# A change to a kernel

A Trainium2 kernel in raw Bass. Each change is traced through the code before it is run; then its result is given, and at the end why.

## The inputs

From the reference program:

~~~python
kernel_name = 'mk_vit_tower_cls_d1_tok_img256_r4_2c8682'
~~~

The reference program's inputs, by name, type and shape:

~~~text
x: float32 [16, 64, 56, 56]
cls_tok: float32 [1, 1, 64]
L0_tok_W1: float32 [576, 64]
L0_tok_b1: float32 [64]
L0_tok_W2: float32 [64, 576]
L0_tok_b2: float32 [576]
L0_tok_W3: float32 [576, 64]
L0_tok_b3: float32 [64]
L0_attn_A_diag: float32 [64]
L0_attn_B: float32 [64, 64, 2]
L0_attn_C: float32 [64, 64, 2]
L0_attn_D: float32 [64]
L0_attn_dt: float32 [64]
L0_ffn_W_gat: float32 [64, 16]
L0_ffn_att_src: float32 [4, 4]
L0_ffn_att_dst: float32 [4, 4]
L0_ffn_b_gat: float32 [16]
L0_ffn_ln_gamma: float32 [16]
L0_ffn_ln_beta: float32 [16]
L0_ffn_W1: float32 [4, 64, 128]
L0_ffn_b1: float32 [4, 128]
L0_ffn_W2: float32 [4, 128, 64]
L0_ffn_b2: float32 [4, 64]
L0_ffn_edge_index: int32 [2, 262144]
~~~

## The kernel

This version passes the check below. Parts that the changes do not touch are left out, as marked.

~~~python
import concourse.bass as bass
from concourse import mybir
from contextlib import ExitStack
f32 = mybir.dt.float32
i32 = mybir.dt.int32
bf16 = mybir.dt.bfloat16
ALU = mybir.AluOpType
ACT = mybir.ActivationFunctionType
AX = mybir.AxisListType
IMAGES, CH, SIDE = 16, 64, 56
TOKENS = SIDE * SIDE
SEQ = TOKENS + 1
NODES = IMAGES * SEQ
ROWS = 8
CHUNK = ROWS * SIDE
# ... lines 16 to 19 left out
FOLD = 4
FP = CHUNK // FOLD
HEADS, EXPERTS = 4, 4
HE = HEADS * EXPERTS
HIDDEN = 128
TW = HE + 2 * HEADS
# ... lines 26 to 28 left out
EDGES = 262144
P = 128
COLS = EDGES // P
HALF = COLS // 2
# ... lines 33 to 36 left out
SAMPLES = COLS // SAMPLE
# ... lines 38 to 41 left out
TAP_PAIRS = 4
# ... lines 43 to 53 left out
GRAPH_STEPS = 19
EMPTY = 4
TURNS = list(range(GRAPH_STEPS)) + [None] * EMPTY + list(range(GRAPH_STEPS, NSTEP)) + [None] * 4
# ... lines 57 to 64 left out
TILES_AFTER = [sorted(stored_after(j) - (stored_after(j - 1) if j else set())) for j in range(GRAPH_STEPS)]
# ... lines 66 to 74 left out
SC = 128
SIZES = [SC] * (COLS // SC - 1) + [112, 16]
SCHUNKS = len(SIZES)
FROM = [sum(SIZES[:k]) for k in range(SCHUNKS)]
assert sum(SIZES) == COLS
# ... lines 80 to 87 left out
PAIRS = OUT_PAIRS + GRAPH_PAIRS
GK = 89
GATE_BATCHES = [GRAPH_NODES, GRAPH_NODES + P * GK, NODES - P * GK]
NODE_BATCHES = [(0, 24), (24, 56), (56, 88), (88, 112), (112, 128)]
# ... lines 92 to 104 stand in the diff
RAW_AT = 26
PSUM_FROM = GRAPH_STEPS + 4
EARLY_STEPS = 17
SCAN_AFTER_TURN = {31: 0, 37: 1, 43: 2, 49: 3, 54: 4, 59: 5, 63: 6}
SCAN_AFTER_PAIR = {4: 7, 14: 8, 24: 9, 35: 10, 44: 11}
GROUP = 4
def turn_source(phase, back):
    src = 0
    for n in range(phase):
        src = 1 - src ^ n % 2
    return 1 - src ^ phase % 2 if back else src
SORTED_IN = 1 - turn_source(6, 1)
def wait(eng, sem, value):
    if value > 0:
        eng.wait_ge(sem, value)
def build(nc, x, cls_tok, tokW1, tokb1, tokW2, tokb2, tokW3, tokb3, A_diag, Bmat, Cmat, Dvec, dtv,
# ... lines 121 to 124 left out
    table = nc.dram_tensor("table", [NODES, TW], f32, kind="Internal").ap()
# ... lines 126 to 131 left out
    with ctx:
# ... lines 133 to 173 left out
        ns = sb("ns", [P, COLS])
        src_i = sb("src_i", [P, COLS], i32)
        ring_all = sb("ring", [P, 2 * SC * TW + COLS])
        ring = [ring_all[:, n * SC * TW:(n + 1) * SC * TW].rearrange("p (a b) -> p a b", b=TW) for n in range(2)]
        assert RW == TW
# ... lines 179 to 195 left out
        arow = sb("arow", [P, TW])
# ... lines 197 to 201 left out
        none = sb("none", [1, RW])
        keys = [ring_all[:, (2 + n) * COLS:(3 + n) * COLS] for n in range(2)]
        dst_in = ns[:, :].bitcast(i32)
        dst_i = early_i[:, 0:COLS].bitcast(i32)
# ... lines 206 to 213 stand in the diff
        ARENA = 28056
        arena = sb("arena", [P, ARENA])
        at = [0]
        def carve(shape, dt=f32, pool=arena, limit=ARENA):
# ... lines 218 to 233 left out
        key = early_words[:, 0:COLS]
# ... lines 235 to 237 left out
        iota_b = early([P], bf16)
        smp_i = early([2, SAMPLES], i32)
        smp = early([2, SAMPLES], bf16)
# ... lines 241 to 256 left out
        t_out = [carve([FOLD, 2 * TW]) for n in range(2)]
# ... lines 258 to 277 left out
        nrow_at = [last_ring * SC * TW + n * NB * RW for n in range(2)]
        nrow = [ring_all[:, n0:n0 + NB * RW].rearrange("p (a b) -> p a b", b=RW) for n0 in nrow_at]
# ... lines 280 to 293 left out
        gated_y = yb + [t.rearrange("p (j e c) -> p j e c", j=FF, e=EXPERTS) for t in ycopy] + \
            [t.rearrange("p t n -> p (t n)").rearrange("p (j e c) -> p j e c", j=FF, e=EXPERTS) for t in yT]
        GATED = len(gated_y)
        ps = ctx.enter_context(nc.psum_tensor("ps", [P, 8 * NT]))
# ... lines 298 to 306 stand in the diff
            raw0 raw1 gath00 gath01 gath10 gath11 scan_used res_st0 res_st1 ex_in ex_done
            ends_ready endsT_done cin_ready exT_in exT_done cin_done fix_in fix_ex fix_exd fixed_ready fixed_st
            expert_in th_in g_sq g_std g_e g_ex gt_ready gt_st ffx0 ffx1 ff0 ff1 out0 out1 hid_done hh_done s_done yT_done
            y_done2 y_read y_copied yst0 yst1 yo_done rows_in nrow00 nrow01 nrow10 nrow11 node_used w_in w_ex
            yin0 yin1 yin2 yin3 yin4 yin5 yin6 yin7 yb_read
            halves_gated halves_summed halves_out""".split()
        S = {n: sem(n) for n in names}
        xin = [S[f"x{n}"] for n in range(SLOTS)]
        own_in = [S["own_in0"], S["own_in1"]]
        tm_st = [S["tm_st0"], S["tm_st1"]]
        raws = [S["raw0"], S["raw1"]]
        gath = [[S["gath00"], S["gath01"]], [S["gath10"], S["gath11"]]]
        search = [S["search0"], S["search1"]]
        scattered = [S["scattered0"], S["scattered1"]]
# ... lines 321 to 331 left out
        partial_v = partial[0:EDGES, :].rearrange("(p c) w -> p (c w)", c=COLS)
        adst_v = adst_d[0:EDGES, :].rearrange("(p c) w -> p (c w)", c=COLS)
# ... lines 334 to 342 left out
        def stage(turn, lag):
# ... lines 344 to 346 left out
        def node_of(j, z):
            image, c = LANES[z][j]
            return image * SEQ + 1 + c * CHUNK
# ... lines 350 to 369 left out
        def _(sp):
            d = sp.dma_start
            d(dst_in, edges[1, :].rearrange("(p t) -> p t", t=COLS)).then_inc(S["edges_in"], 16)
            d(src_i[:, :], edges[0, :].rearrange("(p t) -> p t", t=COLS)).then_inc(S["edges_in"], 16)
            n = [0]
            def w(dst, src):
                n[0] += 1
                sp.dma_start(dst, src, allow_slow_non_contiguous=True).then_inc(S["weights_in"], 16)
# ... lines 378 to 398 left out
            sp.wait_ge(S["consts"], 1)
            rows = slice(TAP_PAIRS * P, TAP_PAIRS * P + CH)
# ... lines 401 to 408 left out
            def load_rows(s):
                for z in range(2):
# ... lines 411 to 413 left out
                    rows = slice(at_row, at_row + r1 - r0)
# ... lines 415 to 418 left out
                    right = slice(1, SIDE)
                    d(va[0:CH, rows, 1:1 + SIDE], src).then_inc(done, 16)
                    d(va[CH:P, rows, 0:SIDE], src).then_inc(done, 16)
# ... lines 422 to 430 left out
            sp.wait_ge(S["pads_zero"], 1)
            for s in range(SLOTS):
                load_rows(s)
            d(adst_v.rearrange("p (a b) -> p a b", b=P), zero_f.unsqueeze(1).broadcast_to([P, COLS * HEADS // P, P]))\
                .then_inc(S["zeroed"], 16)
            d(partial[EDGES:NO_EDGES, :], zero_f[:, 0:RW]).then_inc(S["zeroed"], 16)
            sp.wait_ge(S["cls_sb"], 8)
            for dst, s in ((table.rearrange("(b s) w -> b s w", s=SEQ)[:, 0, :], t_out[0][0:IMAGES, 0, 0:TW]),
                           (h_tok.rearrange("(b s) w -> b s w", s=SEQ)[:, 0, :], h_out[0][0:IMAGES, 0, 0:CH]),
                           (xnT.rearrange("c (b s) -> c b s", s=SEQ)[:, :, 0:1], xn[0][0:CH, 0:IMAGES].unsqueeze(2))):
                d(dst, s, allow_slow_non_contiguous=True).then_inc(S["cls_st"], 16)
            def store_step(j):
                q = j % 2
                sp.wait_ge(S["tmH_out"], j + 1)
# ... lines 445 to 452 stand in the diff
            def search_moves(s):
                if s == SEARCH_AT:
                    sp.wait_ge(S["starts_ready"], 1)
                    d(starts_d[0:GRAPH_NODES, :].rearrange("(p k) w -> p (k w)", p=P), found_i)\
                        .then_inc(S["starts_st"], 16)
                    d(starts_d[GRAPH_NODES:GRAPH_NODES + 1, :], ends_i[0:1, 0:1]).then_inc(S["starts_st"], 16)
                    sp.wait_ge(S["starts_st"], 32)
                    d(ends_i[:, :].rearrange("p (m j) -> p m j", j=FF), starts_d[1:GRAPH_NODES + 1, :]
                      .rearrange("(m p j) w -> p m (j w)", p=P, j=FF)).then_inc(S["ends_in"], 16)
                    d(starts_i.rearrange("p (m j) -> p m j", j=FF), starts_d[0:GRAPH_NODES, :]
                      .rearrange("(m p j) w -> p m (j w)", p=P, j=FF)).then_inc(S["ends_in"], 16)
            def load_own(j):
                q = j % 2
                sp.wait_ge(tm_st[q], 96 * (j // 2 + 1))
                if j >= 2:
                    wait(sp, own_in[q], own_count(j - 2))
                for k0, k1 in spans(TILES_AFTER[j]):
                    d(own_a[:, k0:k1, :], table[k0 * P:k1 * P, HE + HEADS:TW].rearrange("(k p) w -> p k w", p=P))\
                        .then_inc(own_in[q], 16)
            def load_raw(k):
                cols = slice(FROM[k] * HEADS, (FROM[k] + SIZES[k]) * HEADS)
                d(raw[k % 2][:, 0:SIZES[k], :].rearrange("p a b -> p (a b)"), adst_v[:, cols]).then_inc(raws[k % 2], 16)
            def scan_moves(k):
                sp.wait_ge(S["scan_used"], k + 1)
# ... lines 477 to 480 left out
            sp.wait_ge(S["cls_st"], 48)
            for turn, s in enumerate(TURNS):
                if s == SORT_AT:
                    sp.wait_ge(S["sorted_part"], 16)
                    d(keys_d.rearrange("(p a) b -> p (a b)", a=SAMPLES), keys[SORTED_IN]).then_inc(S["keys_st"], 16)
                j = stage(turn, 4)
                if j is not None:
                    store_step(j)
                if j is not None and 0 < j < GRAPH_STEPS:
# ... lines 490 to 496 stand in the diff
                search_moves(s)
                if s == RAW_AT:
                    for done in scattered:
                        sp.wait_ge(done, 16 * P // 2)
                    load_raw(0)
                    load_raw(1)
                if turn in SCAN_AFTER_TURN:
                    scan_moves(SCAN_AFTER_TURN[turn])
            for q in range(2):
                sp.wait_ge(tm_st[q], 96 * (NSTEP // 2))
            sp.sem_inc(S["front_over"], 1)
            sp.wait_ge(S["front_over"], FRONT_OVER)
# ... lines 509 to 513 left out
            for n, g0 in enumerate(GATE_BATCHES):
                if n:
                    sp.wait_ge(S["gt_st"], 16 * n)
                d(th, table[g0:g0 + P * GK, 0:HE].rearrange("(p k) w -> p k w", k=GK)).then_inc(S["th_in"], 16)
                sp.wait_ge(S["gt_ready"], n + 1)
                d(gates[g0:g0 + P * GK, :].rearrange("(p k) w -> p k w", k=GK), g1[:, 0:GK, :]).then_inc(S["gt_st"], 16)
            sp.wait_ge(S["gt_st"], 16 * len(GATE_BATCHES))
# ... lines 521 to 530 left out
            def store_out(k):
                n0 = pair_node(k)
                if k < OUT_PAIRS:
                    sp.wait_ge(S["yo_done"], 2 * k + 2)
                else:
                    sp.wait_ge(S["halves_out"], 2 * (k - OUT_PAIRS) + 2)
# ... lines 537 to 541 left out
            for k in range(PAIRS):
                if k + 2 < PAIRS:
                    sp.wait_ge(S["hid_done"], EXPERTS * (k + 1))
                    load_x(k + 2)
                if k < OUT_PAIRS:
                    if k == OUT_PAIRS - 1:
                        sp.wait_ge(ost[k % 2 ^ 1], 16 * (k // 2 + k % 2))
# ... lines 549 to 551 left out
                else:
                    for z in range(2):
                        hidx = 2 * (k - OUT_PAIRS) + z
                        sp.wait_ge(S["y_copied"], hidx + 1)
# ... lines 556 to 558 left out
            for z in range(2):
                sp.wait_ge(yst[z], 16 * GRAPH_PAIRS)
# ... lines 561 to 566 left out
            sp.wait_ge(res_st[1 - last_ring], 16 * len(SIZES[1 - last_ring::2]))
# ... lines 568 to 570 left out
            for m in range(GRAPH_PAIRS):
                for z in range(2):
                    hidx = 2 * m + z
                    if hidx + BACK < 2 * GRAPH_PAIRS:
                        sp.wait_ge(S["yb_read"], hidx + 1)
# ... lines 576 to 581 left out
            for q in range(2):
                sp.wait_ge(ost[q], 16 * (PAIRS // 2))
        @block.gpsimd
        def _(pool):
# ... lines 586 to 624 left out
            g.nop().then_inc(S["consts"], 1)
# ... lines 626 to 631 left out
            g.nop().then_inc(S["pads_zero"], 1)
# ... lines 633 to 654 left out
            pool.wait_ge(S["keys_st"], 16)
            pool.wait_ge(S["search_ready"], 1)
# ... lines 657 to 660 left out
            pool.wait_ge(S["place_ready"], 1)
            pool.wait_ge(S["zeroed"], 32)
# ... lines 663 to 666 left out
            for j in range(EARLY_STEPS):
                wait(pool, own_in[j % 2], own_count(j))
# ... lines 669 to 671 left out
            pool.wait_ge(S["rows_ready"], 1)
            g.indirect_dma_start(out=arow[:, :], out_offset=None, in_=table[0:GRAPH_NODES, :],
                                 in_offset=off(ap=idx[:, 0:1], axis=0)).then_inc(S["arow_in"], 16)
            for k in range(SCHUNKS):
                if k == 1:
                    for j in range(EARLY_STEPS, GRAPH_STEPS):
                        wait(pool, own_in[j % 2], own_count(j))
# ... lines 679 to 695 left out
            for n, (j0, j1) in enumerate(NODE_BATCHES):
                if n >= 2:
                    pool.wait_ge(S["node_used"], n - 1)
                for j in range(j0, j1):
# ... lines 700 to 703 left out
        def _(pe):
            mm = nc.tensor.matmul
# ... lines 706 to 708 left out
            lo = slice(0, CH)
            mm(bank(4)[lo, 0:N], center[lo, lo], hT[0][lo, 0:N], start=True, stop=True).then_inc(S["cls_ps"], 1)
            pe.wait_ge(S["cls_sb"], 1)
            mm(bank(5)[lo, 0:N], mean[lo, lo], sq1[lo, 0:N], start=True, stop=True).then_inc(S["cls_ps"], 1)
            pe.wait_ge(S["cls_sb"], 2)
            mm(bank(6)[:, 0:N], b_sb[lo, :], u[0][lo, 0:N], start=True, stop=True).then_inc(S["cls_ps"], 1)
            pe.wait_ge(S["cls_sb"], 3)
            mm(bank(7)[lo, 0:N], c_sb[:, :], y[0][:, 0:N], start=True, stop=True).then_inc(S["cls_ps"], 1)
            pe.wait_ge(S["cls_sb"], 4)
            mm(bank(4)[lo, 0:N], center[lo, lo], h2[0][lo, 0:N], start=True, stop=True).then_inc(S["cls_ps"], 1)
            pe.wait_ge(S["cls_sb"], 5)
            mm(bank(5)[lo, 0:N], mean[lo, lo], sq2[lo, 0:N], start=True, stop=True).then_inc(S["cls_ps"], 1)
            pe.wait_ge(S["cls_sb"], 6)
            mm(bank(6)[0:N, 0:TW], xn[0][lo, 0:N], wproj[lo, :], start=True, stop=True)
            mm(bank(6)[0:N, 128:128 + CH], h2[0][lo, 0:N], ident[lo, lo], start=True, stop=True)\
                .then_inc(S["cls_ps"], 1)
            def busy(b, n):
                for i in range(n):
                    mm(bank(b)[:, 0:BUSY_COLS], ident[:, :], w2[:, 0:BUSY_COLS], start=True, stop=True)
            def sort_turns():
                pe.wait_ge(S["h1_done"], SORT_AT + 1)
                pe.wait_ge(S["gate_done"], TILES * SORT_AT)
                pe.wait_ge(S["hT_done"], SORT_AT)
                pe.wait_ge(S["fin_read"], SORT_AT - 1)
                pe.wait_ge(S["xn_done"], SORT_AT - 3)
                pe.wait_ge(S["tmH_out"], SORT_AT - 4)
# ... lines 735 to 753 stand in the diff
                mm(bank(2)[:, 0:1], above, incl[:, P - 1:P], start=True, stop=True).then_inc(S["rowbase_done"], 1)
                busy(4, BUSY_ROWS)
                pe.wait_ge(S["prev_ready"], 1)
                mm(bank(0)[:, 0:1], shift, dst_f[:, COLS - 1:COLS], start=True, stop=True).then_inc(S["prev_done"], 1)
                pe.wait_ge(S["search_ready"], 1)
                pe.wait_ge(S["prev_read"], 1)
            def first_of_next_row(s):
                pe.wait_ge(S["starts_found"], 1)
                pe.wait_ge(S["hT_done"], s)
                mm(bank(4)[:, P:P + 1], below, start_f[:, 0:1], start=True, stop=True).then_inc(S["shifted"], 1)
            def turn_places():
                pe.wait_ge(S["place_f_ready"], 1)
                mm(bank(4)[:, 0:P], start_f, ident[:, :], is_transpose=True).then_inc(S["place_turned"], 1)
            def conv(s, turned):
                pe.wait_ge(xin[s % SLOTS], x_count(s))
                wait(pe, S["tmH_out"], turned)
                o = bank(0)[:, 0:CHUNK]
                for i in range(TAP_PAIRS):
                    for z in range(2):
                        mm(o[lower_upper(z), :], w1[:, i, :], tap_view(s, 2 * i + z), start=i == 0, stop=False,
                           skip_group_check=True)
                mm(o, w1s[:, :], tap_view(s, LAST_TILE), start=False, stop=True, skip_group_check=True)\
                    .then_inc(S["conv_done"], 1)
            def gate_pair(s, i):
                if i == 0:
                    pe.wait_ge(S["h1_done"], s + 1)
                wait(pe, S["prod_done"] if s >= PSUM_FROM else S["gate_done"], TILES * s + 2 * i - 1)
                for z in range(2):
                    mm(bank(1 + (2 * i + z) % 3)[:, 0:CHUNK], w2[lower_upper(z), i * P:(i + 1) * P],
                       h1[lower_upper(z), :], start=True, stop=True).then_inc(S["g_ps"], 1)
            def gate_last(s):
                pe.wait_ge(S["prod_done"] if s >= PSUM_FROM else S["gate_done"], TILES * s + LAST_TILE - 2)
                mm(bank(1 + LAST_TILE % 3)[:, 0:CHUNK], w2s[:, :], h1, start=True, stop=True).then_inc(S["g_ps"], 1)
            def project_pair(s, i, normed):
                if i == 0:
                    wait(pe, S["hT_done"], s)
                    wait(pe, S["ln2_done"], normed)
# ... lines 791 to 799 left out
            for turn, s in enumerate(TURNS):
# ... lines 801 to 806 left out
                if j3 is not None:
                    wait(pe, S["h1_done"], min(first + 1, NSTEP))
# ... lines 809 to 820 left out
                if j0 is not None:
                    pe.wait_ge(S["hT_done"], j0 + 1)
                    wait(pe, S["fin_read"], j0)
# ... lines 824 to 829 left out
                if j2 is not None:
                    pe.wait_ge(S["y_done"], j2 + 1)
                    wait(pe, S["tmX_out"], j2)
# ... lines 833 to 839 left out
                if j0 is not None:
                    pe.wait_ge(S["sq_done"], j0 + 1)
                    mm(bank(7)[:, 0:CHUNK], mean[:, :], sq1, start=True, stop=True).then_inc(S["var_done"], 1)
# ... lines 843 to 850 left out
                if j2 is not None:
                    pe.wait_ge(S["sq2_done"], j2 + 1)
                    wait(pe, S["hT_done"], first)
                    if s == SEARCH_AT:
                        pe.wait_ge(S["place_ready"], 1)
                    mm(bank(4)[:, 0:CHUNK], mean[:, :], sq2, start=True, stop=True).then_inc(S["var2_done"], 1)
# ... lines 857 to 869 left out
            nc.tensor.nop().then_inc(S["front_over"], 1)
# ... lines 871 to 873 left out
            def hidden(k, ee):
# ... lines 875 to 877 left out
                wait(pe, S["hh_done"], EXPERTS * k + ee - 1)
# ... lines 879 to 882 left out
            def second(k, z):
                if z == 0:
                    pe.wait_ge(S["hh_done"], EXPERTS * k + EXPERTS)
                wait(pe, S["yT_done"], 2 * k + z)
# ... lines 887 to 891 left out
            def turn(k, z):
                pe.wait_ge(S["yT_done"], 2 * k + z + 1)
                wait(pe, S["y_read"], 2 * k + z)
# ... lines 895 to 923 left out
            mm(tp[:, VW:2 * VW], vcT[:, 0:P], ident[0:VW, 0:VW], start=True, stop=True).then_inc(S["cin_done"], 1)
            for hidx in range(2 * GRAPH_PAIRS):
# ... lines 926 to 930 left out
                wait(pe, S["halves_out"], hidx - 3)
                for ee in range(EXPERTS):
                    mm(o, ident[:, :], gated_y[hidx % GATED][:, :, ee, :], start=ee == 0, stop=False)
                mm(o, ident[:, :], hr[k % 2][:, z, :, :], start=False, stop=True).then_inc(S["halves_summed"], 1)
        @block.scalar
        def _(act):
# ... lines 937 to 943 left out
            lo = slice(0, CH)
# ... lines 945 to 953 left out
            a(t_out[0][0:N, 0, 0:TW], bank(6)[0:N, 0:TW], ACT.Copy).then_inc(S["cls_sb"], 1)
            a(h_out[0][0:N, 0, 0:CH], bank(6)[0:N, 128:128 + CH], ACT.Copy).then_inc(S["cls_sb"], 1)
            act.wait_ge(S["cls_st"], 48)
            def sort_copies():
                for phase in range(7):
                    for n, h in enumerate((1, 0)):
                        size = 2 ** (phase + 1)
                        cols = slice(h * HALF, (h + 1) * HALF)
                        act.wait_ge(S["turned"], 4 * phase + n + 1)
                        a(keys[turn_source(phase, 0)][:, cols].rearrange("p (m b) -> p m b", b=size)[:, :, size // 2:size],
                          bank(0, 4)[:, cols].rearrange("p (m b) -> p m b", b=size)[:, :, size // 2:size], ACT.Copy)\
                            .then_inc(S["upper_copied"], 1)
# ... lines 966 to 971 stand in the diff
                a(h1, bank(0)[:, 0:CHUNK], ACT.Relu, bias=tb1[:, :]).then_inc(S["h1_done"], 1)
            def sigmoids(s, first, last):
                for t in range(first, last):
                    act.wait_ge(S["g_ps"], TILES * s + t + 1)
                    if s < PSUM_FROM:
                        wait(act, S["prod_done"], TILES * s + t - 2)
# ... lines 978 to 984 left out
            for turn, s in enumerate(TURNS):
                tok, j0, j2, j3 = s is not None, stage(turn, 1), stage(turn, 3), stage(turn, 4)
                if s == SORT_AT:
# ... lines 988 to 993 stand in the diff
                    q = j3 % 2
                    wait(act, tm_st[q], 96 * (j3 // 2))
                    act.wait_ge(S["tmH_done"], j3 + 1)
                    a(h_out[q][0:FP, :, :], bank(0)[0:FP, :].rearrange("p (j w) -> p j w", j=FOLD), ACT.Copy)\
                        .then_inc(S["tmH_out"], 1)
                    act.wait_ge(S["tmX_done"], j3 + 1)
                    a(t_out[q][0:FP, :, :], bank(6)[0:FP, 0:FOLD * 2 * TW].rearrange("p (j w) -> p j w", j=FOLD),
                      ACT.Copy).then_inc(S["tmX_out"], 1)
                if tok:
                    sigmoids(s, 2, 6)
                if j0 is not None:
                    act.wait_ge(S["cent_done"], j0 + 1)
                    wait(act, S["u_done"], j0)
# ... lines 1007 to 1009 left out
                if j2 is not None:
                    act.wait_ge(S["cent2_done"], j2 + 1)
                    wait(act, S["xn_done"], j2)
# ... lines 1013 to 1027 left out
                if turn in SCAN_AFTER_TURN:
                    scan_exp(SCAN_AFTER_TURN[turn])
                if tok and s + 1 < NSTEP:
                    relu(s + 1)
                if tok:
                    act.wait_ge(S["tok_done"], s + 1)
                    wait(act, S["h2_done"], s - 3)
                    a(hT[s % 4], bank(4)[:, 0:CHUNK], ACT.Identity, bias=tb3[:, :]).then_inc(S["hT_done"], 1)
            nc.scalar.drain()
            nc.scalar.nop().then_inc(S["front_over"], 1)
# ... lines 1038 to 1050 left out
            def gelu(k, ee):
                act.wait_ge(S["hid_done"], EXPERTS * k + ee + 1)
                if ee == 0:
                    wait(act, S["s_done"], 2 * k - 2)
                a(hh[k % 2][:, :, ee, :], hid[ee % 2].rearrange("p (z n) -> p z n", z=2), ACT.Gelu,
                  bias=fb1[:, ee:ee + 1]).then_inc(S["hh_done"], 1)
            def with_bias(k, z):
                act.wait_ge(S["s_done"], 2 * k + z + 1)
                wait(act, S["y_done2"], 2 * k + z - 1)
# ... lines 1060 to 1062 left out
            def copy_out(k, z):
                m = k - OUT_PAIRS
                act.wait_ge(S["y_done2"], 2 * k + z + 1)
                wait(act, yst[z], 16 * m)
                a(ycopy[z], yps, ACT.Copy)
                nc.scalar.drain()
                nc.scalar.nop().then_inc(S["y_read"], 1)
                nc.scalar.nop().then_inc(S["y_copied"], 1)
# ... lines 1071 to 1097 left out
            def weights(n):
                j0, j1 = NODE_BATCHES[n]
                act.wait_ge(S["w_in"], n + 1)
                a(sw[:, :, 0:j1 - j0, :], sw[:, :, 0:j1 - j0, :], ACT.Exp).then_inc(S["w_ex"], 1)
# ... lines 1102 to 1114 left out
        def _(dve):
# ... lines 1116 to 1120 left out
            def p_(n):
                return par[:, n:n + 1]
# ... lines 1123 to 1137 left out
            ki = [t.bitcast(i32) for t in keys]
# ... lines 1139 to 1142 left out
            v.tensor_scalar(keys[1], keys[0], signs[:, 0:1], None, ALU.mult)
            v.drain()
            cur = [1]
            def exchange(src, dst, size, c0, n, mirrored=False, upper=None):
                halves = size // 2
                s4 = src[:, c0:c0 + n].rearrange("p (m b) -> p m b", b=size)
                h4 = s4 if upper is None else upper[:, c0:c0 + n].rearrange("p (m b) -> p m b", b=size)
                d4 = dst[:, c0:c0 + n].rearrange("p (m b) -> p m b", b=size)
                low, high = s4[:, :, 0:halves], h4[:, :, halves:size]
                low2, high2 = low, high
                if mirrored:
                    high2 = s4[:, :, size - 1:halves - 1:-1]
                    low2 = s4[:, :, halves - 1::-1]
                v.tensor_tensor(d4[:, :, 0:halves], low, high2, ALU.min)
                v.tensor_tensor(d4[:, :, halves:size], high, low2, ALU.max)
                v.drain()
            def stage_all(size, mirrored=False):
                exchange(keys[cur[0]], keys[1 - cur[0]], size, 0, COLS, mirrored)
                cur[0] = 1 - cur[0]
            def by_halves(sizes, after):
                first = cur[0]
                for h in (1, 0):
                    here = first
                    for size in sizes:
                        exchange(keys[here], keys[1 - here], size, h * HALF, HALF)
                        here = 1 - here
                    after(h, here)
                cur[0] = first if len(sizes) % 2 == 0 else 1 - first
            def signed(phase):
                def after(h, here):
                    cols = slice(h * HALF, (h + 1) * HALF)
                    v.tensor_scalar(keys[1 - here][:, cols], keys[here][:, cols], signs[:, phase + 1:phase + 2], None,
# ... lines 1175 to 1181 stand in the diff
                    exchange(keys[cur[0]], keys[1 - cur[0]], size, 0, COLS, mirrored)
                    cur[0] = 1 - cur[0]
                    staged[0] += 1
            piece = [0]
            def sort_piece():
                size, mirrored = early_stages[staged[0]]
                cols = COLS // 2
                exchange(keys[cur[0]], keys[1 - cur[0]], size, piece[0] * cols, cols, mirrored)
                piece[0] += 1
                if piece[0] == 2:
                    piece[0] = 0
                    cur[0] = 1 - cur[0]
                    staged[0] += 1
            sort_stages(8)
            dve.wait_ge(S["weights_in"], 16 * WEIGHT_LOADS)
            wh = wproj[:, 0:HE].unsqueeze(1).broadcast_to([P, 2, HE])
            v.tensor_tensor(wtmp[:, :, :], wh, att_bc[:, :, :], ALU.mult)
            v.drain()
            v.tensor_reduce(wproj[:, HE:TW], wtmp[:, :, :].rearrange("p a (h e) -> p (a h) e", e=EXPERTS),
                            AX.X, ALU.add)
            v.tensor_scalar(c_sb[CH:P, :], c_sb[CH:P, :], -1.0, None, ALU.mult)
            v.tensor_copy(hT[0][0:CH, 0:IMAGES], cls_c[:, 0:1].broadcast_to([CH, IMAGES]))
            v.drain()
            for z in range(2):
                v.tensor_copy(wproj2[lower_upper(z), z * TW:(z + 1) * TW], wproj[lower_upper(z), :])
            v.drain()
            v.nop().then_inc(S["wp1"], 1)
            dve.wait_ge(S["par_act"], 1)
            seq(lambda: v.tensor_scalar(p_(1), adiag[:, :], 0.0, None, ALU.max),
                lambda: v.tensor_tensor(p_(7), p_(0), p_(0), ALU.mult),
                lambda: v.tensor_tensor(p_(7), p_(7), p_(1), ALU.mult),
                lambda: v.tensor_scalar(p_(7), p_(7), 1.0, None, ALU.add),
                lambda: v.reciprocal(p_(2), p_(7)))
            v.nop().then_inc(S["par_dve"], 1)
            dve.wait_ge(S["par_act"], 2)
            seq(lambda: v.reciprocal(p_(7), p_(3)),
                lambda: v.tensor_tensor(p_(7), p_(7), p_(2), ALU.mult),
# ... lines 1219 to 1227 left out
            while n < STEPS:
# ... lines 1229 to 1238 left out
                v.scalar_tensor_tensor(out=tab_k[:, n:n + m], in0=tab_c[:, 0:m], scalar=p_(5), in1=tab_b[:, 0:m],
                                       op0=ALU.mult, op1=ALU.add)
                sort_piece()
                v.tensor_tensor(p_(6), p_(6), p_(5), ALU.mult)
                v.scalar_tensor_tensor(out=p_(5), in0=p_(5), scalar=2.0, in1=p_(4), op0=ALU.mult, op1=ALU.mult)
                sort_piece()
                v.tensor_tensor(p_(4), p_(4), p_(4), ALU.mult)
                sort_piece()
                v.tensor_tensor(p_(4), p_(4), p_(6), ALU.add)
# ... lines 1248 to 1251 left out
            seq(lambda: v.tensor_tensor(p_(8), p_(1), tab_k[:, CHUNK:STEPS], ALU.mult),
                lambda: v.tensor_scalar(p_(8), p_(8), -1.0, None, ALU.mult))
            seq(lambda: v.tensor_tensor(p_(6), p_(1), p_(0), ALU.mult),
                lambda: v.tensor_tensor(p_(7), p_(2), p_(0), ALU.mult),
                lambda: v.scalar_tensor_tensor(out=tab_a, in0=tab_k, scalar=p_(6), in1=tab_c, op0=ALU.mult, op1=ALU.add),
                lambda: v.tensor_scalar(tab_a, tab_a, p_(7), None, ALU.mult),
                lambda: v.scalar_tensor_tensor(out=tab_b, in0=tab_c, scalar=p_(0), in1=tab_k, op0=ALU.mult, op1=ALU.subtract),
                lambda: v.tensor_scalar(tab_b, tab_b, p_(7), None, ALU.mult))
            N = IMAGES
            lo = slice(0, CH)
# ... lines 1262 to 1271 left out
            v.drain()
            v.tensor_tensor(h2[0][lo, 0:N], h2[0][lo, 0:N], hT[0][lo, 0:N], ALU.add).then_inc(S["cls_sb"], 1)
            dve.wait_ge(S["cls_in"], 2)
            seq(lambda: v.reciprocal(std2[lo, 0:N], std2[lo, 0:N]))
# ... lines 1276 to 1282 stand in the diff
                    for n, h in enumerate((1, 0)):
                        dve.wait_ge(S["upper_copied"], 3 * phase + n + 1)
                        here = 1 - cur[0]
                        exchange(bank(0, 4), keys[here], 2 ** (phase + 1), h * HALF, HALF, upper=keys[1 - here])
                        for b in range(phase, 0, -1):
                            exchange(keys[here], keys[1 - here], 2 ** b, h * HALF, HALF)
                            here = 1 - here
                        v.nop().then_inc(S["half_turned"], 1)
# ... lines 1291 to 1308 stand in the diff
            def sampled_blocks():
                ks = ki[SORTED_IN]
                smp_k = ks.rearrange("p (a b) -> p a b", b=SAMPLE)[:, :, 0]
                for n, shift_by in enumerate((NODE_SHIFT + 7, NODE_SHIFT)):
                    v.tensor_scalar(smp_i[:, n, :], smp_k, shift_by, 127, ALU.logical_shift_right, ALU.bitwise_and)
# ... lines 1314 to 1325 stand in the diff
                dve.wait_ge(S["samples_read"], 4)
                v.tensor_copy(start_f, bank(1)[:, 0:P])
                v.drain()
                v.tensor_tensor_scan(incl, start_f, zero_f, 0.0, ALU.add, ALU.add)
                v.drain()
                v.nop().then_inc(S["rowbase_in"], 1)
                v.tensor_tensor(start_f, incl, start_f, ALU.subtract)
                dve.wait_ge(S["rowbase_done"], 1)
# ... lines 1334 to 1337 left out
                v.nop().then_inc(S["search_ready"], 1)
# ... lines 1339 to 1341 left out
                v.nop().then_inc(S["prev_ready"], 1)
                v.tensor_copy(idx[:, 0:1], dst_f[:, 0:1])
                dve.wait_ge(S["prev_done"], 1)
                v.tensor_tensor(ns[:, 0:1], dst_f[:, 0:1], bank(0)[:, 0:1], ALU.is_equal)
                v.drain()
                v.nop().then_inc(S["prev_read"], 1)
                v.memset(ns[0:1, 0:1], 0.0)
            def segments():
                v.tensor_scalar(src_i[:, :], ki[SORTED_IN], NODE_MASK, None, ALU.bitwise_and)
                v.tensor_tensor(ns[:, 1:COLS], dst_f[:, 1:COLS], dst_f[:, 0:COLS - 1], ALU.is_equal)
# ... lines 1352 to 1355 left out
            def first_starts():
                seq(lambda: v.tensor_tensor_scan(key, ns[:, :], ns[:, :], 1.0, ALU.mult, ALU.mult),
# ... lines 1358 to 1360 left out
                    lambda: v.tensor_scalar(idxf[:, 3:4], fs[:, :], 0.0, None, ALU.is_equal),
# ... lines 1362 to 1378 left out
            def node_starts():
# ... lines 1380 to 1382 left out
                v.nop().then_inc(S["starts_found"], 1)
            def node_places():
# ... lines 1385 to 1388 left out
                dve.wait_ge(S["shifted"], 1)
                v.tensor_tensor(next_f[:, 0:1], bank(4)[:, P:P + 1], beyond, ALU.add)
                v.drain()
                v.nop().then_inc(S["starts_ready"], 1)
# ... lines 1393 to 1395 left out
                v.nop().then_inc(S["place_f_ready"], 1)
            def turned_places():
                dve.wait_ge(S["place_turned"], 1)
                v.tensor_copy(place[:, :], bank(4)[:, 0:P])
                v.drain()
                v.nop().then_inc(S["place_ready"], 1)
            def node_ends():
                dve.wait_ge(S["ends_in"], 32)
# ... lines 1404 to 1411 left out
            def scan(k):
# ... lines 1413 to 1423 left out
                if k == 0:
                    dve.wait_ge(S["arow_in"], 16)
# ... lines 1426 to 1460 left out
                v.nop().then_inc(S["scan_used"], 1)
            def gated(s, first, last):
                for t in range(first, last):
                    dve.wait_ge(S["gate_done"], TILES * s + t + 1)
                    if t == 0:
                        wait(dve, S["tok_done"], s)
# ... lines 1467 to 1471 left out
            rate_ps = bank(7)[:, CHUNK:CHUNK + 1]
            def scan_states(j, z, rate):
                image, c = LANES[z][j]
                init = carry_of(j, z) if c else start
                for n in range(2):
                    f = fin[2 * z + n]
                    v.tensor_tensor_scan(f, rate.broadcast_to([P, CHUNK]), f, init[:, n:n + 1], ALU.mult, ALU.add)
            sort_stages(3)
            tt = slice(1, STEPS)
            last = slice(CHUNK - 1, CHUNK)
            for turn, s in enumerate(TURNS):
                tok, j0, j1, j2 = s is not None, stage(turn, 1), stage(turn, 2), stage(turn, 3)
                from_psum = begun(turn) >= PSUM_FROM
                if j1 is not None:
                    dve.wait_ge(S["bu_done"], j1 + 1)
                    for z in range(2):
                        v.tensor_tensor(fin[2 * z], bank(5 + 2 * z)[:, 0:CHUNK], tab_a[:, tt], ALU.mult)
                        m = v.tensor_tensor(fin[2 * z + 1], bank(5 + 2 * z)[:, 0:CHUNK], tab_b[:, tt], ALU.mult)
                    m.then_inc(S["fin_read"], 1)
# ... lines 1491 to 1502 stand in the diff
                    node_places()
                if tok:
                    gated(s, 2, 6)
                if s == SEARCH_AT:
                    turned_places()
                if turn < SORT_AT:
                    sort_stages(1)
                if j2 is not None:
                    dve.wait_ge(S["co_done"], j2 + 1)
                    wait(dve, S["tmH_done"], j2 - 1)
                    v.scalar_tensor_tensor(out=h2[j2 % 2], in0=u[j2 % 3], scalar=d_sb[:, :],
                                           in1=bank(6)[:, 0:CHUNK], op0=ALU.mult, op1=ALU.add)
                    v.drain()
                    v.tensor_tensor(h2[j2 % 2], h2[j2 % 2], hT[j2 % 4], ALU.add).then_inc(S["h2_done"], 1)
# ... lines 1517 to 1536 stand in the diff
                        scan_states(j1, z, rate_ps)
                if j0 is not None:
                    v.tensor_tensor(u[j0 % 3], bank(5)[:, 0:CHUNK], std1, ALU.mult).then_inc(S["u_done"], 1)
                if j2 is not None:
                    dve.wait_ge(S["std2_done"], j2 + 1)
                    wait(dve, tm_st[j2 % 2], 96 * (j2 // 2))
                    v.tensor_tensor(xn[j2 % 2], bank(6)[:, 0:CHUNK], std2, ALU.mult).then_inc(S["xn_done"], 1)
                if j1 is not None:
                    v.drain()
                    for z in range(2):
                        v.tensor_scalar(carry_of(j1, z)[:, 1:2], fin[2 * z][:, last], tab_c[:, CHUNK:STEPS], None, ALU.mult)
                    v.drain()
                    for z in range(2):
                        v.scalar_tensor_tensor(out=carry_of(j1, z)[:, 0:1], in0=fin[2 * z + 1][:, last], scalar=p_(8),
                                               in1=carry_of(j1, z)[:, 1:2], op0=ALU.mult, op1=ALU.add)
# ... lines 1552 to 1556 left out
                    wait(dve, S["co_done"], j1)
# ... lines 1558 to 1561 left out
                    for z in range(2):
                        v.tensor_copy(carry_of(j1, z)[:, 1:2], y[z][:, last])
                if s == SEARCH_AT - 1:
# ... lines 1565 to 1568 left out
                if turn in SCAN_AFTER_TURN:
                    scan(SCAN_AFTER_TURN[turn])
            v.drain()
            v.nop().then_inc(S["front_over"], 1)
            dve.wait_ge(S["front_over"], FRONT_OVER)
            seq(lambda: v.tensor_reduce(betsum[:, :], bet[:, :].rearrange("p (h e) -> p e h", h=HEADS), AX.X, ALU.add))
            def gate_fn(n, K, A1):
# ... lines 1576 to 1586 left out
                v.nop().then_inc(S["g_sq"], 1)
# ... lines 1588 to 1605 left out
                v.nop().then_inc(S["g_e"], 1)
# ... lines 1607 to 1611 left out
                v.nop().then_inc(S["gt_ready"], 1)
# ... lines 1613 to 1615 left out
            def combine(k, z):
# ... lines 1617 to 1628 left out
                if z == 0:
                    wait(dve, ost[q], 16 * (k // 2))
# ... lines 1631 to 1647 left out
            v.nop().then_inc(S["ends_ready"], 1)
# ... lines 1649 to 1659 left out
            v.nop().then_inc(S["exT_in"], 1)
# ... lines 1661 to 1664 left out
            v.nop().then_inc(S["cin_ready"], 1)
# ... lines 1666 to 1676 left out
            v.nop().then_inc(S["fix_ex"], 1)
# ... lines 1678 to 1681 left out
            v.nop().then_inc(S["fixed_ready"], 1)
# ... lines 1683 to 1686 left out
            for n, (k0, k1) in enumerate(NODE_BATCHES):
# ... lines 1688 to 1701 left out
                v.nop().then_inc(S["w_in"], 1)
# ... lines 1703 to 1711 left out
                v.nop().then_inc(S["node_used"], 1)
                gate_fn(len(GATE_BATCHES) + n, K, g1[:, ks_n, :])
                for hidx in range(k0 // FF, k1 // FF):
                    dve.wait_ge(yin[hidx % BACK], 16 * (hidx // BACK + 1))
                    wait(dve, S["halves_summed"], hidx - GATED + 1)
# ... lines 1717 to 1721 left out
                    v.nop().then_inc(S["halves_gated"], 1)
                    v.nop().then_inc(S["yb_read"], 1)
# ... lines 1724 to 1758 left out
~~~

## The check

Each version is built for the chip and then run in the instruction-level simulator with its race detector on. The run must end, and the outputs must be finite and agree with the reference within bounds. A version can fail by a data race, a semaphore race, a deadlock, NaN or inf, wrong values, a read of memory that it has not written, or a refusal by the build. The simulator fills memory that was never written with NaN and refuses most reads of bytes that still belong to an earlier tile.

## Change 1, to the kernel above

~~~diff
--- before.py
+++ after.py
@@ -92,13 +92,14 @@
 NB = 32
 BACK = 8
 AHEAD = 3
-SORT_AT = 4
-SEARCH_AT = 12
+SORT_AT = 5
+SEARCH_AT = 13
+BY_HALVES = 3
 BUSY_FROM = 4
 BUSY_COLS = 256
 BUSY = 22
 BUSY_ROWS = 4
-BETWEEN = [lambda p: 0, lambda p: 11, lambda p: 3 * p, lambda p: 3 * p]
+BETWEEN = [lambda p: 10 if p else 0, lambda p: 5 if p else 3, lambda p: 3 * p, lambda p: 3 * p]
 FIRST_SEARCHED = 112
 STARTS_AT = 26
 ENDS_AT = 22
@@ -206,8 +207,11 @@
         dst_f = keys[0]
         own_a = e[:, :, :].rearrange("p a b -> p (a b)").rearrange("p (a b) -> p a b", b=HEADS)
         SB = SAMPLES // 4
-        oh = [[ring_all[:, n * SB * P // 2:(n + 1) * SB * P // 2].bitcast(bf16)
-               .rearrange("p (a b) -> p a b", b=SB) for n in (2 * q, 2 * q + 1)] for q in range(2)]
+        SW = SB * P // 2
+        oh = [[ring_all[:, 2 * q * SW:(2 * q + 1) * SW].bitcast(bf16).rearrange("p (a b) -> p a b", b=SB),
+               ring_all[:, (2 * q + 1) * SW:(2 * q + 2) * SW].bitcast(bf16).rearrange("p (b a) -> p b a", b=SB)] for q in range(2)]
+        spread_smp = [ring_all[:, 2 * COLS + q * SW:2 * COLS + (q + 1) * SW].bitcast(bf16)
+                      .rearrange("p (b a) -> p b a", b=SB) for q in range(2)]
         iota_wide = ex[:, :, :, :].rearrange("p z a b -> p (z a b)").bitcast(bf16).rearrange("p (a b) -> p a b", b=SB)
         blocks = ring_all[:, 0:P * SAMPLE].rearrange("p (a b) -> p a b", b=SAMPLE)
         rowbase = sb("rowbase", [P, 1])
@@ -298,9 +302,9 @@
         def bank(n, k=1):
             return ps[:, n * NT:(n + k) * NT]
         names = """consts pads_zero edges_in weights_in cls_ps cls_sb cls_in cls_st par_act par_dve wp1
-            turned nearly_sorted sorted_part half_turned upper_copied prev_ready prev_done prev_read keys_st samples_ready samples_read hist_done
-            rowbase_in rowbase_done wide_ready search_ready search0 search1 starts_found shifted starts_ready starts_st ends_in place_f_ready
-            place_turned place_ready own_in0 own_in1 rows_ready scattered0 scattered1 zeroed arow_in
+            turned quarter_turned nearly_sorted sorted_part half_turned upper_copied prev_ready prev_done prev_read keys_st samples_ready samples_read hist_done
+            rowbase_in rowbase_done wide_ready smp_ready smp_wide search_ready search0 search1 starts_found shifted starts_ready starts_st ends_in place_f_ready
+            place_turned place_ready own_in0 own_in1 last_rows rows_ready scattered0 scattered1 zeroed arow_in
             x0 x1 x2 conv_done h1_done g_ps gate_done prod_done tok_done hT_done cent_done sq_done
             var_done std1_done u_done bu_done fin_read y_done co_done h2_done cent2_done sq2_done var2_done ln2_done
             std2_done xn_done tmH_done tmX_done tmH_out tmX_out tm_st0 tm_st1 front_over
@@ -445,8 +449,14 @@
                 sp.wait_ge(S["tmX_out"], j + 1)
                 for z in range(2):
                     rows = slice(node_of(j, z), node_of(j, z) + CHUNK)
-                    d(table[rows, :].rearrange("(p j) w -> p j w", j=FOLD),
-                      t_out[q][0:FP, :, z * TW:(z + 1) * TW]).then_inc(tm_st[q], 16)
+                    d(table[rows, :].rearrange("(p j) w -> p j w", j=FOLD), t_out[q][0:FP, :, z * TW:(z + 1) * TW])\
+                        .then_inc(S["last_rows"] if j == GRAPH_STEPS - 1 else tm_st[q], 16)
+                if j == GRAPH_STEPS - 1:
+                    sp.wait_ge(S["last_rows"], 32)
+                    sp.sem_inc(tm_st[q], 32)
+                    sp.sem_inc(S["rows_ready"], 1)
+                for z in range(2):
+                    rows = slice(node_of(j, z), node_of(j, z) + CHUNK)
                     d(h_tok[rows, :].rearrange("(p j) w -> p j w", j=FOLD),
                       h_out[q][0:FP, :, lower_upper(z)]).then_inc(tm_st[q], 16)
                     d(xnT[:, rows], xn[q][lower_upper(z), :]).then_inc(tm_st[q], 16)
@@ -490,7 +500,6 @@
                     load_own(j - 1)
                 if j == GRAPH_STEPS - 1:
                     load_own(j)
-                    sp.sem_inc(S["rows_ready"], 1)
                 if s is not None and s + SLOTS < NSTEP:
                     sp.wait_ge(S["prod_done"], TILES * (s + 1))
                     load_rows(s + SLOTS)
@@ -735,19 +744,23 @@
                 pe.wait_ge(S["tmX_out"], SORT_AT - 4)
                 for n in range(28):
                     phase, back, half = n // 4, n // 2 % 2, 1 - n % 2
+                    if phase and n % 4 == 0:
+                        pe.wait_ge(S["nearly_sorted"], phase)
                     busy(4 * back, BETWEEN[n % 4](phase))
                     pe.wait_ge(S["half_turned"] if back else S["sorted_part"], n // 4 * 2 + n % 2 + 1)
                     src = turn_source(phase, back)
                     for cb in range(half * 8, half * 8 + 8):
                         m = mm(bank(4 * back, 4)[:, cb * P:(cb + 1) * P], keys[src][:, cb * P:(cb + 1) * P],
                                ident[:, :], is_transpose=True)
+                        if back and cb == 3:
+                            m.then_inc(S["quarter_turned"], 1)
                     m.then_inc(S["turned"], 1)
-                pe.wait_ge(S["nearly_sorted"], 1)
+                pe.wait_ge(S["nearly_sorted"], 7)
                 busy(4, BUSY)
                 for b in range(4):
                     pe.wait_ge(S["samples_ready"], b + 1)
                     for i in range(SB):
-                        m = mm(bank(1)[:, 0:P], oh[b % 2][0][:, :, i], oh[b % 2][1][:, :, i],
+                        m = mm(bank(1)[:, 0:P], oh[b % 2][0][:, :, i], oh[b % 2][1][:, i, :],
                                start=b == 0 and i == 0, stop=b == 3 and i == SB - 1)
                     m.then_inc(S["samples_read"], 1)
                 pe.wait_ge(S["rowbase_in"], 1)
@@ -966,6 +979,12 @@
                     act.wait_ge(S["turned"], 4 * phase + 3)
                     a(keys[turn_source(phase, 1)][:, HALF:COLS], bank(4, 4)[:, HALF:COLS], ACT.Copy)\
                         .then_inc(S["upper_copied"], 1)
+            def spread_samples():
+                act.wait_ge(S["smp_ready"], 1)
+                for b in range(4):
+                    wait(act, S["samples_ready"], b - 1)
+                    a(spread_smp[b % 2], smp[:, 1, b * SB:(b + 1) * SB].unsqueeze(2).broadcast_to([P, SB, P]), ACT.Copy)\
+                        .then_inc(S["smp_wide"], 1)
             def relu(s):
                 act.wait_ge(S["conv_done"], s + 1)
                 wait(act, S["g_ps"], TILES * s)
@@ -988,6 +1007,7 @@
                     act.wait_ge(S["wp1"], 1)
                     a(iota_wide, iota_b.unsqueeze(2).broadcast_to([P, P, SB]), ACT.Copy).then_inc(S["wide_ready"], 1)
                     sort_copies()
+                    spread_samples()
                 if tok:
                     sigmoids(s, 0, 2)
                 if j3 is not None:
@@ -1175,7 +1195,7 @@
                                     ALU.mult).then_inc(S["sorted_part"], 1)
                 return after
             early_stages = [(2 ** b, b == k) for k in range(1, 11) for b in range(k, 0, -1)]
-            early_stages += [(2 ** b, b == 11) for b in (11, 10, 9, 8)]
+            early_stages += [(2 ** b, b == 11) for b in range(11, BY_HALVES, -1)]
             staged = [0]
             def sort_stages(n):
                 for size, mirrored in early_stages[staged[0]:staged[0] + n]:
@@ -1276,7 +1296,7 @@
             v.tensor_tensor(xn[0][lo, 0:N], bank(4)[lo, 0:N], std2[lo, 0:N], ALU.mult).then_inc(S["cls_sb"], 1)
             def sort_rest():
                 sort_stages(len(early_stages))
-                by_halves([2 ** b for b in range(7, 0, -1)], signed(0))
+                by_halves([2 ** b for b in range(BY_HALVES, 0, -1)], signed(0))
                 cur[0] = 1 - cur[0]
                 for phase in range(7):
                     assert cur[0] == turn_source(phase, 0), phase
@@ -1291,18 +1311,26 @@
                     cur[0] = here
                     assert cur[0] == turn_source(phase, 1), phase
                     dve.wait_ge(S["upper_copied"], 3 * phase + 3)
-                    dve.wait_ge(S["turned"], 4 * phase + 4)
-                    exchange(bank(4, 4), keys[1 - cur[0]], COLS, 0, COLS, upper=keys[cur[0]])
+                    above_, into = keys[cur[0]], keys[1 - cur[0]]
+                    for n in range(2):
+                        if n == 0:
+                            dve.wait_ge(S["quarter_turned"], phase + 1)
+                        else:
+                            dve.wait_ge(S["turned"], 4 * phase + 4)
+                        low, high = [slice(c0, c0 + HALF // 2) for c0 in (n * HALF // 2, HALF + n * HALF // 2)]
+                        v.tensor_tensor(into[:, low], bank(4, 4)[:, low], above_[:, high], ALU.min)
+                        v.tensor_tensor(into[:, high], above_[:, high], bank(4, 4)[:, low], ALU.max)
+                    v.drain()
                     cur[0] = 1 - cur[0]
-                    for b in (10, 9, 8):
+                    for b in range(10, BY_HALVES, -1):
+                        if b == BUSY_FROM:
+                            v.nop().then_inc(S["nearly_sorted"], 1)
                         stage_all(2 ** b)
                     if phase < 6:
-                        by_halves([2 ** b for b in range(7, 0, -1)], signed(phase + 1))
+                        by_halves([2 ** b for b in range(BY_HALVES, 0, -1)], signed(phase + 1))
                         cur[0] = 1 - cur[0]
                     else:
-                        for b in range(7, 0, -1):
-                            if b == BUSY_FROM:
-                                v.nop().then_inc(S["nearly_sorted"], 1)
+                        for b in range(BY_HALVES, 0, -1):
                             stage_all(2 ** b)
                 assert cur[0] == SORTED_IN
                 v.nop().then_inc(S["sorted_part"], 2)
@@ -1314,12 +1342,15 @@
                 v.drain()
                 v.tensor_copy(smp, smp_i)
                 v.drain()
+                v.nop().then_inc(S["smp_ready"], 1)
                 dve.wait_ge(S["wide_ready"], 1)
                 for b in range(4):
                     wait(dve, S["samples_read"], b - 1)
-                    for n in range(2):
-                        v.tensor_tensor(oh[b % 2][n], smp[:, n, b * SB:(b + 1) * SB].unsqueeze(1).broadcast_to([P, P, SB]),
-                                        iota_wide, ALU.is_equal)
+                    v.tensor_tensor(oh[b % 2][0], smp[:, 0, b * SB:(b + 1) * SB].unsqueeze(1).broadcast_to([P, P, SB]),
+                                    iota_wide, ALU.is_equal)
+                    dve.wait_ge(S["smp_wide"], b + 1)
+                    v.tensor_tensor(oh[b % 2][1], spread_smp[b % 2], iota_b.unsqueeze(1).broadcast_to([P, SB, P]),
+                                    ALU.is_equal)
                     v.drain()
                     v.nop().then_inc(S["samples_ready"], 1)
                 v.tensor_scalar(dst_i, ks, NODE_SHIFT, NODE_MASK, ALU.logical_shift_right, ALU.bitwise_and)
@@ -1491,12 +1522,16 @@
                 if s == SORT_AT:
                     sort_rest()
                     sampled_blocks()
+                    v.tensor_copy(rate_ps, p_(3))
+                    v.drain()
                 if s == SORT_AT + 1:
                     segments()
                 if s == STARTS_AT:
                     first_starts()
                 if s == SEARCH_AT:
                     node_starts()
+                if turn < SORT_AT:
+                    sort_stages(1)
                 if tok:
                     gated(s, 0, 2)
                 if s == SEARCH_AT:
@@ -1517,20 +1552,18 @@
                 if tok:
                     gated(s, 6, LAST_TILE)
                 if turn < SORT_AT:
-                    sort_stages(2)
+                    sort_stages(1)
                 if j1 is not None and not from_psum:
                     v.drain()
-                    scan_states(j1, 0, p_(3))
+                    scan_states(j1, 0, rate_ps if turn >= SORT_AT else p_(3))
                 if tok:
                     gated(s, LAST_TILE, TILES)
                 if turn < SORT_AT:
-                    sort_stages(2)
+                    sort_stages(1)
                 if j1 is not None and not from_psum:
-                    scan_states(j1, 1, p_(3))
+                    scan_states(j1, 1, rate_ps if turn >= SORT_AT else p_(3))
                 if j0 is not None:
                     dve.wait_ge(S["std1_done"], j0 + 1)
-                if s == PSUM_FROM:
-                    v.tensor_copy(rate_ps, p_(3))
                 if j1 is not None and from_psum:
                     v.drain()
                     for z in range(2):
~~~

### Trace

1. The diff, in its order.
- Constants: SORT_AT 4→5, SEARCH_AT 12→13, new BY_HALVES = 3, new BETWEEN counts for the PE filler matmuls.
- `oh[q][1]` becomes [P, SB, P]; new `spread_smp[q]` at words `2 * COLS + q * SW` of `ring_all`.
- New semaphores quarter_turned, smp_ready, smp_wide, last_rows.
- `store_step`: table stores go first; step 18 counts them on last_rows, then `sem_inc(tm_st[q], 32)` and rows_ready. The old rows_ready after `load_own(j)` is removed.
- PE: nearly_sorted wait in each phase, quarter_turned after cb 3, new rhs indexing of `oh`.
- ACT: `spread_samples`.
- DVE: stage split at BY_HALVES, quartered exchange from banks 4-5, new one-hot compare.
- DVE loop: sort stages redistributed; `rate_ps` (bank 7) is written in turn SORT_AT and read by scans from then on.

2. Is the stage count still right? `early_stages` is 55 plus b = 11..4 (8), so 63 against 59 before: parity unchanged. Per turn the loop did 1+2+2 = 5 stages over 4 turns, and now does 1+1+1+1 = 4 over 5 turns, 20 both ways. In a phase, b = 10..4 is 7 stages and by_halves 3, formerly 3 and 7. The sum is 10 both times, and both by_halves counts are odd, so the `turn_source` asserts hold.

3. nearly_sorted. `range(10, 3, -1)` includes b = 4, so one increment falls in each of seven phases. PE waits for p at n = 4p, p = 1..6, and for 7 at the end. Phase p-1's increment needs only turned ≤ 4p, which PE has already issued: no cycle. The filler into bank 0 at n = 4p comes after DVE has finished with banks 0-3 of phase p-1, as `stage_all` drains before the nop.

4. quarter_turned. With back = 1 and half = 0, cb runs 0..7, and cb 3 ends column 511, bank 4. DVE's n = 0 reads bank 4 and `above_[:, 1024:1536]`; n = 1 waits turned 4p+4 and reads bank 5. PE is meanwhile writing bank 5 from `keys[cur]`, while DVE writes `keys[1 - cur]`. Banks and buffers are distinct. The min/max pairs match the old size-2048 exchange.

5. Does `spread_smp` collide with live keys? Evaluating `turn_source(6, 1)`: src goes 1,1,0,0,1,1, and the result is 0, so SORTED_IN = 1. The live keys are at words 6144-8191 and keys[0] at 4096-6143. SAMPLE is not printed; `oh` takes 4·SW words below live keys, and SW = 1024 would fill 0-4095, with spread exactly in keys[0]. ACT starts after smp_ready, which follows the last drain. Block b reuses a buffer after samples_ready ≥ b-1, i.e. block b-2 has been compared. DVE waits smp_wide ≥ b+1 before reading. `dst_f` is keys[0], written later by the DVE that read it. Nothing is unordered here, and the values up to 127 are exact in bf16.

6. tm_st accounting for j = 18, q = 0. The six stores gave 96; now 32 come from `sem_inc` and 64 from four DMAs. Could the 32 satisfy step 16's wait for 864? SP reached this point after `tmH_out` ≥ 19, and ACT sent that only after `wait(act, tm_st[q], 96 * (j3 // 2))`, which is 864. The next target is 960, the full total. That closes.

7. What did the removed rows_ready carry? Formerly the SP order at j = 18 was store_step(18), `load_own(17)`, `load_own(18)`, then rows_ready. `load_own(17)` waits tm_st[1] ≥ 96·9 = 864, and `load_own(18)` waits tm_st[0] ≥ 960. rows_ready therefore meant that the table rows of every step up to 18 had landed. Now rows_ready is raised inside store_step(18), after `sp.wait_ge(S["last_rows"], 32)` only. The two table stores of step 17 (q = 1) are counted on tm_st[1].

8. Has anything waited for tm_st[1] ≥ 864 by then? SP in the j = 17 turn ran store_step(17) and load_own(16), which waits tm_st[0] ≥ 864. ACT's wait for step 18 is on tm_st[0]; its tm_st[1] ≥ 864 wait belongs to j3 = 19. DVE's `wait(dve, tm_st[j2 % 2], 96 * (j2 // 2))` reaches tm_st[1] ≥ 864 only at j2 = 19, which the four None turns place later. No printed wait on tm_st[1] covers step 17.

9. Who reads on rows_ready? Pool waits own_in only for `range(EARLY_STEPS)`, steps 0..16, then rows_ready, then issues the indirect gather `in_=table[0:GRAPH_NODES, :]` into arow. Steps 17 and 18 of own_in are waited only at `k == 1`, so the gathers preceding that rely on rows_ready. Own_in 17 would have implied step 17's rows, but it comes too late. Lines 669-671 are unseen, but the separate wait at k == 1 shows where 17 is taken in.

10. Does queue order close it? Step 17's stores go out on SP before step 18's. The Trainium skill, on DMA, states that completion is not FIFO per issuing engine and that nothing orders DMAs across the 16 engines; a strongly ordered increment covers earlier writes only on an engine that posts it. Table stores have an outer dimension FP = 448/4 = 112, divisible by 16, on both sides, so k may be 16 for both. Then each engine's last_rows increment would follow its own step-17 writes, making actual stale data unlikely. A wait on last_rows is still not a wait on step 17's semaphore, and it may be that a detector working from semaphores sees a DRAM write and a gather unordered.

11. rate_ps. It is `bank(7)[:, CHUNK:CHUNK + 1]`, column 448. In the earlier code both its copy and its scans stood after `dve.wait_ge(S["std1_done"], j0 + 1)`. Now in turns from SORT_AT, `scan_states(j1, 0, rate_ps ...)` runs before that wait. PE's `mm(bank(7)[:, 0:CHUNK], mean[:, :], sq1 ...)` waits only sq_done j0+1. Does sq_done depend on DVE's scan? The sigmoids on ACT for t < 6 need prod_done up to tile 2, which precede the scan; nothing printed ties the variance matmul to its end. So PE may write bank 7, all quadrants, while DVE streams the broadcast scalar from bank 7.

12. Are disjoint columns enough? The Trainium skill on PSUM says no: two engines on one bank × quadrant collide even at disjoint columns, raising PSUM_COLLISION. The next use of bank 7 by bu needs u_done, which follows the scans, so only the variance write and the std1 read are exposed. The new copy after `sampled_blocks()` has the same exposure: after prev_read PE is free to go on to that turn's variance matmul, and only the short tail of DVE work precedes the copy.

13. Operand legality: the scan has one PSUM and one SBUF tensor input, the same form as the from_psum path. A start=True matmul in bank 7 clears bits, not data, so the rate survives.

14. Ranking. The sort, sample and semaphore-count changes hold. Two pairs remain in doubt: bank 7 between DVE's early rate_ps accesses and the variance matmul, met first from turn 5; and step 17's table stores against Pool's gathers after the early rows_ready. Both are data races; the first is open on most turns from SORT_AT up to PSUM_FROM. The forecast is a race, with some doubt about how strictly each is detected.

Verdict before the run: it fails with a data race (chance of passing: 24 in 100).

### Result

The version failed with a data race.

~~~text
PsumBankConflict: PSUM bank conflict (core 0): DVE READ(ps) and the earlier PE WRITE(ps) both use PSUM bank 7, partitions 0-31, and nothing orders them: the earlier instruction is PE instruction #739 and engine DVE is only synchronized with PE instructions through #738.
Prior Instruction I-11363 :  PE Matmult wait:S[sq_done]>=5 out=[dt.float32@ps_set+3584:[[4096, 128], [1, 448]]] in=[dt.float32@arena_set+13336:[[28056, 128], [1, 448]], dt.float32@mean_set:[[128, 128], [1, 128]]] start_tensor_calc=True stop_tensor_calc=True tile_size=(128, 128) tile_position=(0, 0)  update:S[var_done]++1
Current Instruction I-22631 : DVE TensorScalarPtr out=[dt.float32@arena_set+17368:[[28056, 128], [1, 448]]] in=[dt.float32@ps_set+4032:[[4096, 128], [0, 448]], dt.float32@carry_set:[[32, 128], [1, 1]], dt.float32@arena_set+17368:[[28056, 128], [1, 448]]] op0=AluOpType.mult reverse0=False op1=AluOpType.add reverse1=False apply_transpose=False is_tensor_scalar_addr=False is_scalar_tensor_tensor=True is_tensor_tensor_scan=True negate_second_output=False 
~~~

## Trying a fix

Step 11 found it: the TensorScalarPtr reading `ps_set+4032` (7·512 + 448) is turn 5's scan on `rate_ps`; PE's `sq_done` ≥ 5 matmul writes `ps_set+3584`. Such scans belong after `std1_done`. For step 9's gap the patch also adds step 17's `tm_st[1]` wait.

~~~diff
--- before.py
+++ after.py
@@ -454,4 +454,5 @@
                 if j == GRAPH_STEPS - 1:
                     sp.wait_ge(S["last_rows"], 32)
+                    sp.wait_ge(tm_st[1 - q], 96 * (j // 2))
                     sp.sem_inc(tm_st[q], 32)
                     sp.sem_inc(S["rows_ready"], 1)
@@ -1554,16 +1555,16 @@
                 if turn < SORT_AT:
                     sort_stages(1)
-                if j1 is not None and not from_psum:
+                if j1 is not None and turn < SORT_AT:
                     v.drain()
-                    scan_states(j1, 0, rate_ps if turn >= SORT_AT else p_(3))
+                    scan_states(j1, 0, p_(3))
                 if tok:
                     gated(s, LAST_TILE, TILES)
                 if turn < SORT_AT:
                     sort_stages(1)
-                if j1 is not None and not from_psum:
-                    scan_states(j1, 1, rate_ps if turn >= SORT_AT else p_(3))
+                if j1 is not None and turn < SORT_AT:
+                    scan_states(j1, 1, p_(3))
                 if j0 is not None:
                     dve.wait_ge(S["std1_done"], j0 + 1)
-                if j1 is not None and from_psum:
+                if j1 is not None and turn >= SORT_AT:
                     v.drain()
                     for z in range(2):
~~~

From turn 5 both PSUM scans follow `std1_done`, hence the variance write and its read, and precede `u_done`, which guards the next write of bank 7. The early copy precedes `prod_done` counts that ACT awaits before squaring. The new SP wait asks for 864, nine odd steps already issued, so it cannot deadlock. The remaining risk is a later fault, after the sort, that the first message hid. Chance of passing: 80 in 100.

The patched version passed the check.

The run confirms that the scans' new place passes the check; the patched version was not run on a chip. Behind `std1_done` the patch cures the bank fault and keeps PSUM rates from turn 5. It gives up the early scans' overlap with that wait; scanning with `p_(3)` at the old place is another possible mend. The `tm_st` wait was not tested alone, and also holds `rows_ready` for step 17's other stores. That `std1_done` follows the read of the variance and that `u_done` guards bank 7 rests on left-out lines. If `stage(turn, lag)` gives `TURNS[turn - lag]` (its lines are left out too), turn 20 has a `j1` but no `j0`, hence no `u_done` of its own, and other waits must order its scans before the next write of bank 7.

## Why change 1 failed

The columns are disjoint, but the rule goes by bank: the Trainium skill's PSUM page says that two engines on one bank × quadrant collide even at disjoint columns. Before the change the scans on `rate_ps` ran only under `from_psum`, behind the `std1_done` wait, and the earlier ones read `p_(3)`. A chip would be harmed too if the accesses overlap in time: the page gives error 1004 and wrong data.

The trace in hindsight. Step 11 and the bank rule of step 12 decided it, and the pair is the one reported. Step 12 is false where it says that the new copy "has the same exposure": ACT's `sigmoids(s, 2, 6)` wait for `prod_done` of tiles that DVE gates only after the copy and its drain, and they stand before ACT's step on `cent_done`, which likely leads to `sq_done` (its lines are left out). The report agrees, since it names a scan's read and not the copy's earlier write.

Step 10's claim that a detector "sees a DRAM write and a gather unordered" is not borne out by either run: the first stopped in turn 5, before step 17's stores, and the patched version has the added wait. Step 14's "Both are data races" therefore says too much; one pair is confirmed. Whether the gather needed that wait is not settled by either run.

Step 12's `u_done` protection rests on left-out lines, and step 5's SW = 1024 was a supposition. The pass fits the closing of steps 2 to 6.

To carry over. When a change moves an access to a PSUM bank, list every other engine's access to that bank in the same quadrants, at any column, and check that some wait still orders each pair.
